# A change to a kernel

A Trainium2 kernel in raw Bass. Each change is traced through the code before it is run; then its result is given, and at the end why.

## The inputs

From the reference program:

~~~python
kernel_name = 'mk_conv_seq_d2_conv_nchw64_r2_2a6a9c'
~~~

The reference program's inputs, by name, type and shape:

~~~text
x: float32 [8, 32, 128, 128]
L0_conv_conv_w: float32 [72, 32]
L0_conv_bn_gamma: float32 [72]
L0_conv_bn_beta: float32 [72]
L0_conv_bn_mean: float32 [72]
L0_conv_bn_var: float32 [72]
L0_conv_lamb_l: float32 [32]
L0_conv_lamb_h: float32 [32]
L0_conv_inside_all: float32 [32, 1, 1]
L1_conv_w1: float32 [32, 32, 20, 20]
~~~

## The kernel

This version passes the check below. Parts that the changes do not touch are left out, as marked.

~~~python
from contextlib import ExitStack
import numpy as np
import concourse.bass as bass
from concourse import mybir
N, C, H = 8, 32, 128
MODES = 20
GROUPS, TAPS = 8, 9
J, Q, S = 4, 3, 2
SQ = S * Q
PLANE = SQ * MODES
HALFP = Q * MODES
HALF = 33
NW = 2 * HALF
NF = MODES + 1
TRIPLES = 12
BPAD = 32
REACH = 4
SLOTS = 12
EDGE = SLOTS - 1
LANES = MODES + 1
MAIN = EDGE * LANES
NTAB = MAIN + 9
FILTERS = GROUPS * TAPS
KROWS = 80
FREQ = ([2, 1, 0, 19, 18, 3, 4, 5, 15, 16, 17], [6, 7, 8, 12, 13, 14, 9, 10, 11, None, None])
FORWARD = ((2, -1), (5, 1), (0, 1), (6, 1))
MIRROR = ((2, 1), (10, -1), (5, -1), (8, -1))
DC_SLOT = 2
O_LT = 0
O_RU = O_LT + 2 * 64
O_BT = O_RU + 4 * 64
O_L = O_BT + N * N
O_EYE = O_L + 6 * 64
O_EX = O_EYE + 4 * C
O_TW = O_EX + J * PLANE
O_LH = O_TW + 2 * NW
O_TURN = O_LH + 3 * H
NC128 = O_TURN + S * Q * C
P_TAB = 0
P_OWN = 4 * NTAB
P_LH = P_OWN + 3 * C
P_BN = P_LH + 3 * C
NPAR = P_BN + 4
def frequency(s, j, q):
    a = min(Q * j + q, MODES // 2)
    return a if s == 0 else (MODES - a) % MODES
def column(s, b):
    return b if s == 0 else (MODES - b) % MODES
def channel_order():
    return np.array([2 * (g * 8 + t * 4 + i) + e for t in range(2) for g in range(2)
                     for e in range(2) for i in range(4)])
def gaussian():
    k = np.exp(-0.5 * np.arange(-REACH, REACH + 1, dtype=np.float32) ** 2)
    return (k / k.sum()).astype(np.float64)
def blur_matrix(n):
    k = gaussian()
    m = np.zeros((n, n))
    for o in range(n):
        for i in range(2 * REACH + 1):
            m[o, min(max(o + i - REACH, 0), n - 1)] += k[i]
    return m
def constants():
# ... lines 63 to 75 left out
    lt = np.tile(lt.reshape(H // 2, 2 * 64), (2, 1))
# ... lines 77 to 85 left out
    ru = np.tile(ru, (2, 1))
# ... lines 87 to 162 left out
    tw = np.tile(tw.reshape(2, 2 * BPAD, NW).transpose(1, 0, 2).reshape(2 * BPAD, 2 * NW), (2, 1))
# ... lines 164 to 178 left out
    for s in range(S):
        for q in range(Q):
            at = O_TURN + (s * Q + (q if s == 0 else Q - 1 - q)) * C
            wide[q * C:(q + 1) * C, at:at + C] = blur_matrix(C).T[:, order]
    narrow = np.zeros((KROWS, P_LH), np.float32)
    narrow[:, P_TAB:P_OWN] = tab.reshape(KROWS, -1)
    group = channel_order() // (C // GROUPS)
    narrow[:FILTERS, P_OWN:P_OWN + C] = (np.arange(FILTERS) // TAPS)[:, None] == group[None]
    narrow[FILTERS, P_OWN + C:P_OWN + 2 * C] = 1
    narrow[FILTERS + 1, P_OWN + 2 * C:P_LH] = -1
    return wide, narrow
def hartley_conv_kernel(nc, x, wide, narrow, conv_wt, mix_w, out):
    fp32 = mybir.dt.float32
    ALU = mybir.AluOpType
    ACT = mybir.ActivationFunctionType
    HC = C // 2
    RING = 3
    EARLY = 5
    NCOL = N + N - EARLY
    PER_BANK = 512 // (2 * J * NCOL)
    weight = blur_matrix(N)
    shared_at = np.cumsum(np.count_nonzero(weight[:, EARLY:], axis=1)).tolist()
    def view(ap, *dims):
        return bass.AP(tensor=ap.tensor, offset=ap.offset, ap=[ap.ap[0], *[list(d) for d in dims]])
    def from_(n, least):
        return not isinstance(n, int) or n >= least
    ctx = ExitStack()
    with ctx:
        def sb(name, shape):
            return ctx.enter_context(nc.sbuf_tensor(name, shape, fp32))
        def sem(name):
            return ctx.enter_context(nc.semaphore(name))
        x_ring = sb("x_ring", [128, RING, HC, 2, H])
        k_wide = sb("k_wide", [128, NC128])
        k_tab = sb("k_tab", [KROWS, NPAR])
        conv_sb = sb("conv_sb", [C, FILTERS])
        w_sb = sb("w_sb", [128, S * Q * MODES, C])
        y_sb = sb("y_sb", [128, 2, 8, 4, 32])
        spec = sb("spec", [128, 3, SLOTS, 32])
        prod = sb("prod", [128, 2, EDGE, LANES])
        edges = sb("edges", [128, 6, 32])
        edges_t = sb("edges_t", [128, 6, C])
        basis = sb("basis", [128, C])
        bn = sb("bn", [KROWS, 6])
        gain = sb("gain", [KROWS, 3, C])
        gmask = sb("gmask", [KROWS, C])
        lf = sb("lf", [96, 1])
        warm = sb("warm", [KROWS, 1])
        kb = sb("kb", [KROWS, C])
        parts = sb("parts", [128, 2, 3, HALFP])
# ... lines 229 to 236 left out
        ps = ctx.enter_context(nc.psum_tensor("ps", [128, 8, 512], fp32))
# ... lines 238 to 241 left out
        idle_ready, cleared = sem("idle_ready"), sem("cleared")
        s1_done, y_out, s2_done, spec_out = map(sem, ("s1_done", "y_out", "s2_done", "spec_out"))
        setup, root_done, logit_done, lf_done, kb_done, coef_done = map(
            sem, ("setup", "root_done", "logit_done", "lf_done", "kb_done", "coef_done"))
        edge_done, edges_out, prod_done, basis_done, basis_out, sums_done, parts_done = map(
            sem, ("edge_done", "edges_out", "prod_done", "basis_done", "basis_out", "sums_done", "parts_done"))
        spread_done, acc_done, placed, placed_act, placed_dve, share_step = map(
            sem, ("spread_done", "acc_done", "placed", "placed_act", "placed_dve", "share_step"))
        zeroed, mixin_dve, mixin_act, mix_done, mixed_act, mixed_dve = map(
            sem, ("zeroed", "mixin_dve", "mixin_act", "mix_done", "mixed_act", "mixed_dve"))
        gaps_zero, turned, modes_out, t_done, cols_act, cols_dve = map(
            sem, ("gaps_zero", "turned", "modes_out", "t_done", "cols_act", "cols_dve"))
        f_done, rows_act, rows_dve = map(sem, ("f_done", "rows_act", "rows_dve"))
        out_done = [sem(f"out_done{i}") for i in range(2)]
        B_Z, B_COEF, B_SMALL = 4, 6, 7
        AT_LOGIT, AT_BASIS, AT_SUM = 0, 16, 64
        B_T, B_F = 3, (5, 6, 7)
        B_TURN, B_MIX = 1, (0, 5, 6, 7)
        def const(offset, *dims):
            return view(k_wide[:, offset:offset + 1], *dims)
        block = ctx.enter_context(nc.Block())
        CHUNKS = [(s, r, 6 if s == 0 else 5) for s in range(3) for r in range(2)]
        PLACED = (1, 1, 2, 2, 3, 3)
        ROUND = 3
        @block.sync
        def _(sp):
            by_pair = x.rearrange("n (i e) (k r) w -> n (e k) i (r w)", e=2, r=2)
            def load(n, g):
                u = n % RING
                if n >= RING:
                    sp.wait_ge(s1_done, 2 * (n - RING) + g + 1)
                sp.dma_start(x_ring[:, u, 8 * g:8 * g + 8, :, :].rearrange("p i r w -> p i (r w)"),
                             by_pair[n, :, 8 * g:8 * g + 8, :]).then_inc(x_in[2 * u + g], 16)
# ... lines 275 to 277 left out
            sp.dma_start(k_tab[:, P_OWN:], narrow[:, P_OWN:]).then_inc(filter_in, 16)
            sp.dma_start(conv_sb[:, :], conv_wt).then_inc(filter_in, 16)
            load(1, 0)
            load(1, 1)
# ... lines 282 to 294 left out
            def store(n, u):
                for s in range(3):
                    sp.wait_ge(rows_act, n * ROUND + PLACED[2 * s])
                    sp.wait_ge(rows_dve, n * ROUND + PLACED[2 * s])
                    pairs = to_pair[bass.ds(n, 1), :, s:HC:3, :].rearrange("a q k e -> q (a k) e")
                    sp.dma_start(pairs, rows[:, u, s:HC:3, :, :].rearrange("q k r w -> q k (r w)")
                                 ).then_inc(out_done[u], 16)
# ... lines 302 to 309 left out
        def _(pe):
            def keep_busy(count):
                for _ in range(count):
                    nc.tensor.matmul(ps[:, 0, 0:256], idle[:, 0:128], idle[:, :], start=True, stop=True)
            def stage1(n, g):
                u = n % RING
                pe.wait_ge(x_in[2 * u + g], 16 * (n // RING + 1))
                if n > 0:
                    pe.wait_ge(y_out, 2 * (n - 1) + g + 1)
                for r in range(2):
                    for e in range(2):
                        rows_in = slice(64 * e, 64 * e + 64)
                        for t in range(2):
                            last = nc.tensor.matmul(ps[64 * t:64 * t + 64, 2 * g + e, :],
                                                    k_wide[rows_in, O_LT + 64 * r:O_LT + 64 * r + 64],
                                                    x_ring[rows_in, u, 8 * g + 4 * t:8 * g + 4 * t + 4, r, :],
                                                    start=(r == 0), stop=(r == 1))
                last.then_inc(s1_done, 1)
            def stage2(n, g):
                if n == 0 and g == 0:
                    pe.wait_ge(turn_in, 16)
                pe.wait_ge(y_out, 2 * n + g + 1)
                if n > 0 and g == 0:
                    pe.wait_ge(spec_out, n)
                for block_w in range(4):
                    for t in range(2):
                        rows_in = slice(64 * t, 64 * t + 64)
                        for half in range(2):
                            last = nc.tensor.matmul(
                                view(ps[64 * half:64 * half + 64, B_Z + t, 8 * g:8 * g + 1], (1, 8), (16, SLOTS)),
                                k_wide[rows_in, O_RU + 64 * block_w:O_RU + 64 * block_w + 64],
                                y_sb[rows_in, g, :, block_w, half * SLOTS:(half + 1) * SLOTS],
                                start=(block_w == 0), stop=(block_w == 3))
                last.then_inc(s2_done, 1)
            def logits(n):
                if n == 0:
                    pe.wait_ge(filter_in, 32)
                pe.wait_ge(spec_out, n + 1)
                if n > 0:
                    pe.wait_ge(parts_done, n if n < N - 2 else (n - 1))
                nc.tensor.matmul(ps[0:FILTERS, B_SMALL, AT_LOGIT:AT_LOGIT + 1], conv_sb[:, :],
                                 spec[0:C, n % 3, DC_SLOT, 0:1], start=True, stop=True).then_inc(logit_done, 1)
            def coefficients(n):
                if n == 0:
                    pe.wait_ge(table_in, 16)
                pe.wait_ge(kb_done, n + 1)
                if n > 0:
                    pe.wait_ge(prod_done, n)
                for quad in range(4):
                    last = nc.tensor.matmul(ps[32 * quad:32 * quad + 32, B_COEF, 0:NTAB], kb[:, :],
                                            k_tab[:, P_TAB + quad * NTAB:P_TAB + (quad + 1) * NTAB],
                                            start=True, stop=True)
                last.then_inc(coef_done, 1)
            def edge_sums(n):
                if n == 0:
                    pe.wait_ge(sums_in, 16)
                pe.wait_ge(edges_out, n + 1)
                if n >= N - 3:
                    pe.wait_ge(lf_done, min(n + 2, N))
                if n > 0:
                    pe.wait_ge(parts_done, n)
                for k in range(3):
                    for side in range(2):
                        i = 3 * side + k
                        last = nc.tensor.matmul(ps[64 * side:64 * side + 64, B_SMALL, AT_BASIS:AT_BASIS + C],
                                                const(O_L + 64 * i, (1, 64)), edges_t[:, i, :],
                                                start=(k == 0), stop=(k == 2))
                last.then_inc(basis_done, 1)
            def mode_sums(n):
                pe.wait_ge(prod_done, n + 1)
                pe.wait_ge(basis_out, n + 1)
                u = n % 2
                def out_at(j, lo, hi):
                    return ps[32 * j:32 * j + 32, B_SMALL, AT_SUM + lo:AT_SUM + hi]
                def plus_minus(half, sign):
                    return const(O_EYE + (half * 2 + sign) * C, (1, C))
                for j in range(J):
                    at, step = FORWARD[j]
                    nc.tensor.matmul(out_at(j, 0, PLANE), plus_minus(j // 2, 0),
                                     view(prod[:, u, at, 0:1], (0, 2), (step * LANES, Q), (1, MODES)),
                                     start=True, stop=False)
                for pl in range(2):
                    for j in range(J):
                        at, step = MIRROR[j]
                        nc.tensor.matmul(out_at(j, pl * HALFP, (pl + 1) * HALFP), plus_minus(j // 2, 1 - pl),
                                         view(prod[:, u, at, MODES:MODES + 1], (step * LANES, Q), (-1, MODES)),
                                         start=False, stop=False)
                for j in range(J):
                    last = nc.tensor.matmul(out_at(j, 0, PLANE), basis[:, :], const(O_EX + j * PLANE, (1, PLANE)),
                                            start=False, stop=True)
                last.then_inc(sums_done, 1)
            pe.wait_ge(idle_ready, 1)
            keep_busy(6)
            pe.wait_ge(tables_in, 16)
            for n in range(N):
                stage1(n, 0)
                if n > 2:
                    edge_sums(n - 3)
                if n > 0:
                    stage2(n - 1, 1)
                if n > 2:
                    mode_sums(n - 3)
                stage1(n, 1)
                if n > 1:
                    logits(n - 2)
                stage2(n, 0)
                if n > 1:
                    coefficients(n - 2)
            logits(N - 2)
            stage2(N - 1, 1)
            edge_sums(N - 3)
            coefficients(N - 2)
            mode_sums(N - 3)
            logits(N - 1)
            edge_sums(N - 2)
            coefficients(N - 1)
            mode_sums(N - 2)
            edge_sums(N - 1)
            mode_sums(N - 1)
            pe.wait_ge(rest_in, 16)
            keep_busy(2)
            for half in weights_in:
                pe.wait_ge(half, 16)
            pe.wait_ge(mixin_dve, 1)
            pe.wait_ge(mixin_act, 1)
            pe.wait_ge(placed, N - EARLY)
            pe.wait_ge(placed_dve, 1)
            pe.wait_ge(placed_act, 1)
            for b in range(MODES):
                at = (b % PER_BANK) * 2 * J * NCOL
                for q in range(Q):
                    for s in range(S):
                        last = nc.tensor.matmul(
                            view(ps[q * C:(q + 1) * C, B_MIX[b // PER_BANK], at:at + 1], (1, 2 * J * NCOL)),
                            w_sb[:, (s * Q + q) * MODES + b, :],
                            mixin[:, q * MODES + b, :, 1 - s:3 - s, :], start=(s == 0), stop=(s == 1))
                if b % PER_BANK == PER_BANK - 1 or b == MODES - 1:
                    last.then_inc(mix_done, 1)
            def turn(n):
                if shared_at[n] > 0:
# ... lines 450 to 452 left out
                for s in range(S):
                    for j in range(J):
                        here = [q for q in range(Q) if (Q * j + q <= MODES // 2 if s == 0
                                                        else 0 < Q * j + q < MODES // 2)]
                        a = Q * j + here[0] if s == 0 else MODES - (Q * j + here[-1])
                        first = here[0] if s == 0 else Q - 1 - here[-1]
                        for quad in range(4):
                            to = (a + quad % 2) * HC
                            at = O_TURN + (s * Q + first) * C + quad // 2 * HC
                            last = nc.tensor.matmul(
                                ps[32 * quad:32 * quad + 32, B_TURN + n % 2, to:to + len(here) * HC],
                                mixed[:, n, s * J + j, :],
                                view(k_wide[0:Q * C, at:at + 1], (C, len(here)), (1, HC)), start=True, stop=True)
                last.then_inc(turned, 1)
            def await_modes(n):
                pe.wait_ge(modes_out, n + 1)
                if from_(n, 1):
                    pe.wait_ge(cols_act, n)
                    pe.wait_ge(cols_dve, n)
            def to_columns(n, u):
                for t in range(TRIPLES // 2):
                    for g in range(2):
                        rows_in = slice(64 * g, 64 * g + 64)
                        for p in range(2):
                            last = nc.tensor.matmul(ps[64 * p:64 * p + 64, B_T + g, t * NW:(t + 1) * NW],
                                                    modes[rows_in, u, 3 * t * NF:3 * t * NF + 64],
                                                    k_wide[rows_in, O_TW + p * NW:O_TW + (p + 1) * NW],
                                                    start=True, stop=True)
                last.then_inc(t_done, 1)
            def to_rows(n, u, part, next_columns=False):
                if part == 0:
                    pe.wait_ge(cols_act, n + 1)
                    pe.wait_ge(cols_dve, n + 1)
                for k in range(3 * part, 3 * part + 3):
                    s, r, nt = CHUNKS[k]
                    if k >= 3:
                        pe.wait_ge(rows_dve if k % 2 == 0 else rows_act, n * ROUND + PLACED[k - 3])
                    elif from_(n, 1):
                        pe.wait_ge(rows_dve if k % 2 == 0 else rows_act, (n - 1) * ROUND + PLACED[k + 3])
                    if k == 2 and next_columns:
                        await_modes(n + 1)
                    for g in range(2):
                        last = nc.tensor.matmul(ps[64 * g:64 * g + 64, B_F[k % 3], 0:nt * NW],
                                                const(O_LH + s * H + r * H // 2, (1, H // 2)),
                                                cols[:, u, 6 * g:6 * g + nt, :], start=True, stop=True)
                    last.then_inc(f_done, 1)
            pe.wait_ge(gaps_zero, 1)
            pe.wait_ge(mixed_dve, 2)
# ... lines 501 to 506 left out
            for n in range(N):
# ... lines 508 to 512 left out
                to_rows(n, n % 2, 1)
        def place_modes(copy, u):
            return copy(view(modes[:, u, 0:1], (NF, HC), (1, NF)), view(ps[:, B_TURN + u, 0:1], (1, HC), (HC, NF)))
        def place_rows(copy, k, u):
            s, r, nt = CHUNKS[k]
            return copy(view(rows[:, u, s, r, 0:1], (3 * 2 * H, nt), (H - HALF, 2), (1, HALF)),
                        view(ps[:, B_F[k % 3], 0:1], (NW, nt), (HALF, 2), (1, HALF)))
        def unmix(copy, bank):
            b0, nb = bank * PER_BANK, min(PER_BANK, MODES - bank * PER_BANK)
            step = 2 * J * NCOL
            copy(view(mixed[:, 0, 0, b0:b0 + 1], (BPAD, J), (S * J * BPAD, NCOL), (1, nb)),
                 view(ps[0:Q * C, B_MIX[bank], 0:1], (2 * NCOL, J), (1, NCOL), (step, nb)))
            skip = 0
            if bank == 0:
                skip = 1
                copy(view(mixed[:, 0, J, 0:1], (BPAD, J), (S * J * BPAD, NCOL)),
                     view(ps[0:Q * C, B_MIX[bank], NCOL:NCOL + 1], (2 * NCOL, J), (1, NCOL)))
            first, at = MODES - b0 - skip, NCOL + skip * step
            return copy(view(mixed[:, 0, J, first:first + 1], (BPAD, J), (S * J * BPAD, NCOL), (-1, nb - skip)),
                        view(ps[0:Q * C, B_MIX[bank], at:at + 1], (2 * NCOL, J), (1, NCOL), (step, nb - skip)))
        def place_sums(j):
            part = slice(C * j, C * j + C)
            return nc.vector.tensor_copy(
                view(mixin[part, 0, j, 0, 0:1], (NCOL, 2), (J * 3 * NCOL, Q * MODES), (1, N)),
                view(acc[part, 0, 0:1], (Q * MODES, 2), (1, Q * MODES), (PLANE, N)))
        def place_minus_odd(j):
            part = slice(C * j, C * j + C)
            return nc.scalar.mul(view(mixin[part, 0, j, 2, 0:1], (J * 3 * NCOL, Q * MODES), (1, N)),
                                 view(acc[part, 0, 0:1], (1, Q * MODES), (PLANE, N)), -1.0)
        def place_raw(copy, n, j):
            part, at = slice(C * j, C * j + C), N + n - EARLY
            return copy(view(mixin[part, 0, j, 0, at:at + 1], (NCOL, 3), (J * 3 * NCOL, HALFP)),
                        parts[part, n % 2, :, :])
        @block.scalar
        def _(act):
            act.dma_start(k_wide[:, O_LT:O_RU], wide[:, O_LT:O_RU]).then_inc(tables_in, 16)
            def filters(n):
                act.wait_ge(logit_done, n + 1)
                nc.scalar.activation(lf[0:FILTERS, :], ps[0:FILTERS, B_SMALL, AT_LOGIT:AT_LOGIT + 1], ACT.Tanh,
                                     bias=bn[0:FILTERS, 5:6], scale=bn[0:FILTERS, 4:5]).then_inc(lf_done, 1)
                act.wait_ge(lf_done, n + 1)
                if n > 0:
                    act.wait_ge(coef_done, n)
                nc.scalar.mul(kb[:, :], gmask[:, :], lf[0:KROWS, :]).then_inc(kb_done, 1)
            def keep_basis(n):
                act.wait_ge(basis_done, n + 1)
                if n > 0:
                    act.wait_ge(sums_done, n)
                nc.scalar.copy(basis[:, :], ps[:, B_SMALL, AT_BASIS:AT_BASIS + C]).then_inc(basis_out, 1)
            def keep_parts(n):
                act.wait_ge(sums_done, n + 1)
                if 1 < n:
                    act.wait_ge(acc_done, min(n - 1, EARLY))
                if n - 2 >= EARLY:
                    act.wait_ge(placed, n - 1 - EARLY)
                done = nc.scalar.copy(view(parts[:, n % 2, 0, 0:1], (1, PLANE)),
                                      ps[:, B_SMALL, AT_SUM:AT_SUM + PLANE])
                if n >= EARLY:
                    done = nc.scalar.mul(parts[:, n % 2, 2, :], ps[:, B_SMALL, AT_SUM:AT_SUM + HALFP], -1.0)
                done.then_inc(parts_done, 1)
            act.wait_ge(setup, 1)
            nc.scalar.activation(bn[:, 1:2], bn[:, 0:1], ACT.Sqrt).then_inc(root_done, 1)
            act.wait_ge(root_done, 1)
            nc.scalar.activation(warm[:, :], bn[:, 1:2], ACT.Tanh)
            act.wait_ge(setup, 4)
            for n in range(N - 3):
                if n > 0:
                    keep_basis(n - 1)
                    keep_parts(n - 1)
                filters(n)
            keep_basis(N - 4)
            keep_parts(N - 4)
            filters(N - 3)
            filters(N - 2)
            keep_basis(N - 3)
            act.wait_ge(acc_done, EARLY)
            act.wait_ge(zeroed, 2)
            place_minus_odd(0)
            keep_parts(N - 3)
            filters(N - 1)
            keep_basis(N - 2)
            place_minus_odd(1)
            keep_parts(N - 2)
            keep_basis(N - 1)
            place_minus_odd(2)
            keep_parts(N - 1)
            place_minus_odd(3).then_inc(mixin_act, 1)
            act.wait_ge(parts_done, N)
            place_raw(nc.scalar.copy, N - 1, 0)
            place_raw(nc.scalar.copy, N - 1, 1).then_inc(placed_act, 1)
            for i in range(2):
                act.wait_ge(mix_done, 2 * i + 1)
                unmix(nc.scalar.copy, 2 * i).then_inc(mixed_act, 1)
            def modes_step(n, u):
                act.wait_ge(turned, n + 1)
                if from_(n, 2):
                    act.wait_ge(t_done, n - 1)
                place_modes(nc.scalar.copy, u).then_inc(modes_out, 1)
            def cols_step(n, u):
                act.wait_ge(t_done, n + 1)
                nc.scalar.copy(cols[:, u, 0:6, :], ps[:, B_T, 0:6 * NW]).then_inc(cols_act, 1)
            def rows_step(n, u, it, chunks):
                if from_(it, 1) and chunks[0] < 3:
                    act.wait_ge(out_done[u], it * 48)
                for k in chunks:
                    act.wait_ge(f_done, n * 6 + k + 1)
                    place_rows(nc.scalar.copy, k, u).then_inc(
                        rows_act, 1)
            def write_step(n, u, it):
                rows_step(n, u, it, (0, 2))
                cols_step(n + 1, 1 - u)
                modes_step(n + 2, u)
                rows_step(n, u, it, (4,))
# ... lines 626 to 638 left out
        def _(dve):
            tt = nc.vector.tensor_tensor
            nc.vector.memset(idle[:, :], 0.5).then_inc(idle_ready, 1)
            nc.vector.memset(lf[:, :], 1.0)
            nc.vector.memset(edges[:, :, :], 0.0).then_inc(cleared, 1)
            def turn_rows(n, g):
                dve.wait_ge(s1_done, 2 * n + g + 1)
                if n > 0:
                    dve.wait_ge(s2_done, 2 * (n - 1) + g + 1)
                nc.vector.transpose(view(y_sb[:, g, 0, 0, 0:1], (1, 1024)),
                                    view(ps[:, 2 * g, 0:1], (1, 1024))).then_inc(y_out, 1)
            def turn_columns(n):
                dve.wait_ge(s2_done, 2 * n + 2)
                if n > 2:
                    dve.wait_ge(prod_done, n - 2)
                nc.vector.transpose(view(spec[:, n % 3, 0, 0:1], (1, SLOTS * 32)),
                                    view(ps[:, B_Z, 0:1], (16, SLOTS), (512, 2), (1, 16))).then_inc(spec_out, 1)
            def products(n):
                u, v = n % 2, n % 3
                dve.wait_ge(coef_done, n + 1)
                dve.wait_ge(spec_out, n + 1)
                if n > 0:
                    dve.wait_ge(edges_out, n)
                else:
                    dve.wait_ge(cleared, 1)
                tt(edges[:, 0:3, 0:LANES + 2], view(spec[:, v, EDGE, 0:1], (0, 3), (1, LANES + 2)),
                   view(ps[:, B_COEF, MAIN:MAIN + 1], (1, 3), (0, LANES + 2)), ALU.mult)
                tt(view(edges[:, 3, 0:1], (32, 3), (EDGE, 2), (1, EDGE)),
                   view(spec[:, v, 0, LANES:LANES + 1], (0, 3), (1, 2), (32, EDGE)),
                   view(ps[:, B_COEF, MAIN + 3:MAIN + 4], (1, 3), (3, 2), (0, EDGE)), ALU.mult).then_inc(edge_done, 1)
                dve.wait_ge(edge_done, n + 1)
                if n > 0:
                    dve.wait_ge(basis_done, n)
                nc.vector.transpose(view(edges_t[:, 0, 0:1], (1, 6 * 32)),
                                    view(edges[:, 0, 0:1], (1, 6 * 32))).then_inc(edges_out, 1)
                if n > 1:
                    dve.wait_ge(sums_done, n - 1)
                tt(prod[:, u, :, :], spec[:, v, 0:EDGE, 0:LANES],
                   view(ps[:, B_COEF, 0:1], (LANES, EDGE), (1, LANES)), ALU.mult).then_inc(prod_done, 1)
            turn_rows(0, 0)
            turn_rows(0, 1)
            dve.wait_ge(filter_in, 32)
            def bn_at(i):
                return k_tab[:, P_BN + i:P_BN + i + 1]
            def row_of(i):
                return k_tab[:, P_LH + i * C:P_LH + (i + 1) * C]
            def own(i):
                return k_tab[:, P_OWN + i * C:P_OWN + (i + 1) * C]
            nc.vector.tensor_scalar(bn[:, 0:1], bn_at(3), 1e-5, None, ALU.add).then_inc(setup, 1)
            nc.vector.scalar_tensor_tensor(gain[:, 0, :], row_of(2), 1.0, row_of(0), op0=ALU.add, op1=ALU.mult)
            tt(gain[:, 1, :], row_of(2), row_of(0), ALU.mult)
            nc.vector.scalar_tensor_tensor(gain[:, 2, :], row_of(1), 1.0, own(1), op0=ALU.add,
                                           op1=ALU.mult).then_inc(setup, 1)
            dve.wait_ge(setup, 2)
            tt(gain[:, 0, :], gain[:, 0, :], own(0), ALU.mult)
            tt(gain[:, 1, :], gain[:, 1, :], own(2), ALU.mult)
            dve.wait_ge(root_done, 1)
            nc.vector.reciprocal(bn[:, 2:3], bn[:, 1:2]).then_inc(setup, 1)
            dve.wait_ge(setup, 3)
            tt(bn[:, 3:4], bn[:, 2:3], bn_at(0), ALU.mult)
            tt(gmask[:, :], gain[:, 0, :], gain[:, 1, :], ALU.add).then_inc(cleared, 1)
            dve.wait_ge(cleared, 2)
            tt(gmask[:, :], gmask[:, :], gain[:, 2, :], ALU.add)
            nc.vector.tensor_scalar(bn[:, 4:5], bn[:, 3:4], 1.0 / (H * H), None, ALU.mult)
            tt(bn[:, 0:1], bn[:, 3:4], bn_at(2), ALU.mult).then_inc(cleared, 1)
            dve.wait_ge(cleared, 3)
            tt(bn[:, 5:6], bn_at(1), bn[:, 0:1], ALU.subtract).then_inc(setup, 1)
            for n in range(1, N):
                turn_rows(n, 0)
                turn_columns(n - 1)
                turn_rows(n, 1)
                if n > 1:
                    products(n - 2)
            turn_columns(N - 1)
            products(N - 2)
            dve.wait_ge(acc_done, EARLY)
            dve.wait_ge(zeroed, 2)
            place_sums(0)
            products(N - 1)
            place_sums(1)
            place_sums(2)
            place_sums(3).then_inc(mixin_dve, 1)
            dve.wait_ge(parts_done, N)
            place_raw(nc.vector.tensor_copy, N - 1, 2).then_inc(placed_dve, 1)
            for quad in range(4):
                at = NF - 1 if quad % 2 == 0 else 0
                last = nc.vector.memset(ps[32 * quad:32 * quad + 32, B_TURN:B_TURN + 2, at * HC:at * HC + HC], 0.0)
            last.then_inc(gaps_zero, 1)
            for i in range(2):
                dve.wait_ge(mix_done, 2 * i + 2)
                unmix(nc.vector.tensor_copy, 2 * i + 1).then_inc(mixed_dve, 1)
            dve.wait_ge(mixed_dve, 2)
            dve.wait_ge(mixed_act, 2)
            steps = [0]
            def add_shares(n):
                for k in range(EARLY, N):
                    if weight[n, k]:
                        if steps[0]:
                            dve.wait_ge(share_step, steps[0])
                        steps[0] += 1
                        nc.vector.scalar_tensor_tensor(
                            mixed[:, n, :, 0:MODES], mixed[:, N + k - EARLY, :, 0:MODES], float(weight[n, k]),
                            mixed[:, n, :, 0:MODES], op0=ALU.mult, op1=ALU.add).then_inc(share_step, 1)
            def cols_step(n, u):
                dve.wait_ge(t_done, n + 1)
                nc.vector.tensor_copy(cols[:, u, 6:TRIPLES, :],
                                      ps[:, B_T + 1, 0:(TRIPLES - 6) * NW]).then_inc(cols_dve, 1)
            def rows_step(n, u, it, chunks):
                if from_(it, 1) and chunks[0] < 3:
                    dve.wait_ge(out_done[u], it * 48)
                for k in chunks:
                    dve.wait_ge(f_done, n * 6 + k + 1)
                    place_rows(nc.vector.tensor_copy, k, u).then_inc(
                        rows_dve, 1)
            add_shares(0)
# ... lines 754 to 756 left out
            for n in range(N):
# ... lines 758 to 762 left out
                rows_step(n, n % 2, n // 2, (3, 5))
        @block.gpsimd
        def _(pool):
            tt = nc.gpsimd.tensor_tensor
            nc.gpsimd.memset(mixin[:, :, :, :, :], 0.0)
            nc.gpsimd.memset(mixed[:, :, :, :], 0.0).then_inc(zeroed, 1)
            nc.gpsimd.memset(modes[:, :, :], 0.0)
            nc.gpsimd.memset(rows[:, :, :, :, :], 0.0).then_inc(zeroed, 1)
            pool.wait_ge(sums_in, 16)
            def spread_step(n):
                pool.wait_ge(parts_done, n + 1)
                lo = max(n - REACH, 0)
                src = view(parts[:, n % 2, 0, 0:1], (0, N - lo), (1, PLANE))
                weight = const(O_BT + n * N + lo, (1, N - lo), (0, PLANE))
                if n == 0:
                    tt(acc[:, :, :], src, weight, ALU.mult).then_inc(acc_done, 1)
                    return
                pool.wait_ge(acc_done, n)
                tt(spread[:, lo:, :], src, weight, ALU.mult).then_inc(spread_done, 1)
                pool.wait_ge(spread_done, n)
                tt(acc[:, lo:, :], acc[:, lo:, :], spread[:, lo:, :], ALU.add).then_inc(acc_done, 1)
            for n in range(EARLY):
                spread_step(n)
            pool.wait_ge(zeroed, 2)
            for n in range(EARLY, N):
                pool.wait_ge(parts_done, n + 1)
                for j in (range(J) if n < N - 1 else (J - 1,)):
                    last = place_raw(nc.gpsimd.tensor_copy, n, j)
                last.then_inc(placed, 1)
def kernel(**inputs):
    import concourse.bacc as bacc
    from concourse.bass_utils import run_bass_kernel_spmd
    wide, narrow = constants()
    order = channel_order()
    w1 = np.asarray(inputs["L1_conv_w1"])[order]
    a_at = np.array([[[frequency(s, j, q) for q in range(Q)] for s in range(S)] for j in range(J)])
    b_at = np.array([[column(s, b) for b in range(MODES)] for s in range(S)])
    mix_w = w1[:, :, a_at[:, :, :, None], b_at[None, :, None, :]]
    mix_w = mix_w.transpose(2, 0, 3, 4, 5, 1).reshape(J * C, S * Q * MODES, C)
    mix_w = np.ascontiguousarray(mix_w)
    def per_channel(a):
        return np.broadcast_to(np.asarray(a).reshape(C)[order], (KROWS, C))
    def per_filter(a):
        a = np.asarray(a).reshape(FILTERS, 1)
        return np.concatenate([a, a[:KROWS - FILTERS]], 0)
    narrow = np.concatenate(
        [narrow] + [per_channel(inputs[f"L0_conv_{k}"]) for k in ("lamb_l", "lamb_h", "inside_all")]
        + [per_filter(inputs[f"L0_conv_bn_{k}"]) for k in ("gamma", "beta", "mean", "var")], 1)
    arrays = {
        "x": np.ascontiguousarray(inputs["x"]),
        "wide": wide,
        "narrow": np.ascontiguousarray(narrow, dtype=np.float32),
        "conv_wt": np.ascontiguousarray(np.asarray(inputs["L0_conv_conv_w"]).T[order]),
        "mix_w": mix_w,
    }
    nc = bacc.Bacc("TRN2", target_bir_lowering=False, num_devices=1)
    args = [nc.dram_tensor(k, a.shape, mybir.dt.from_np(a.dtype), kind="ExternalInput").ap()
            for k, a in arrays.items()]
    out = nc.dram_tensor("out", (N, C, H, H), mybir.dt.float32, kind="ExternalOutput").ap()
    hartley_conv_kernel(nc, *args, out)
    result = run_bass_kernel_spmd(nc, [arrays], core_ids=[0])
    return result.results[0]["out"]
~~~

## The check

Each version is built for the chip and then run in the instruction-level simulator with its race detector on. The run must end, and the outputs must be finite and agree with the reference within bounds. A version can fail by a data race, a semaphore race, a deadlock, NaN or inf, wrong values, a read of memory that it has not written, or a refusal by the build. The simulator fills memory that was never written with NaN and refuses most reads of bytes that still belong to an earlier tile.

## Change 1, to the kernel above

~~~diff
--- before.py
+++ after.py
@@ -193,7 +193,7 @@
     ACT = mybir.ActivationFunctionType
     HC = C // 2
     RING = 3
-    EARLY = 5
+    EARLY = 4
     NCOL = N + N - EARLY
     PER_BANK = 512 // (2 * J * NCOL)
     weight = blur_matrix(N)
@@ -255,6 +255,8 @@
         out_done = [sem(f"out_done{i}") for i in range(2)]
         B_Z, B_COEF, B_SMALL = 4, 6, 7
         AT_LOGIT, AT_BASIS, AT_SUM = 0, 16, 64
+        SMALL = [B_SMALL] * (N - 3) + [0, B_SMALL, 2]
+        COEF = [B_COEF] * (N - 2) + [1, B_COEF]
         B_T, B_F = 3, (5, 6, 7)
         B_TURN, B_MIX = 1, (0, 5, 6, 7)
         def const(offset, *dims):
@@ -345,18 +347,28 @@
                 if n == 0:
                     pe.wait_ge(filter_in, 32)
                 pe.wait_ge(spec_out, n + 1)
-                if n > 0:
-                    pe.wait_ge(parts_done, n if n < N - 2 else (n - 1))
-                nc.tensor.matmul(ps[0:FILTERS, B_SMALL, AT_LOGIT:AT_LOGIT + 1], conv_sb[:, :],
+                if n == N - 3:
+                    pe.wait_ge(y_out, 2 * N - 1)
+                elif n == N - 2:
+                    pe.wait_ge(parts_done, N - 3)
+                elif n == N - 1:
+                    pe.wait_ge(y_out, 2 * N)
+                elif n > 0:
+                    pe.wait_ge(parts_done, n)
+                nc.tensor.matmul(ps[0:FILTERS, SMALL[n], AT_LOGIT:AT_LOGIT + 1], conv_sb[:, :],
                                  spec[0:C, n % 3, DC_SLOT, 0:1], start=True, stop=True).then_inc(logit_done, 1)
             def coefficients(n):
                 if n == 0:
                     pe.wait_ge(table_in, 16)
                 pe.wait_ge(kb_done, n + 1)
-                if n > 0:
+                if n == N - 2:
+                    pe.wait_ge(y_out, 2 * N - 1)
+                elif n == N - 1:
+                    pe.wait_ge(prod_done, N - 2)
+                elif n > 0:
                     pe.wait_ge(prod_done, n)
                 for quad in range(4):
-                    last = nc.tensor.matmul(ps[32 * quad:32 * quad + 32, B_COEF, 0:NTAB], kb[:, :],
+                    last = nc.tensor.matmul(ps[32 * quad:32 * quad + 32, COEF[n], 0:NTAB], kb[:, :],
                                             k_tab[:, P_TAB + quad * NTAB:P_TAB + (quad + 1) * NTAB],
                                             start=True, stop=True)
                 last.then_inc(coef_done, 1)
@@ -364,14 +376,12 @@
                 if n == 0:
                     pe.wait_ge(sums_in, 16)
                 pe.wait_ge(edges_out, n + 1)
-                if n >= N - 3:
-                    pe.wait_ge(lf_done, min(n + 2, N))
-                if n > 0:
+                if 0 < n < N - 3:
                     pe.wait_ge(parts_done, n)
                 for k in range(3):
                     for side in range(2):
                         i = 3 * side + k
-                        last = nc.tensor.matmul(ps[64 * side:64 * side + 64, B_SMALL, AT_BASIS:AT_BASIS + C],
+                        last = nc.tensor.matmul(ps[64 * side:64 * side + 64, SMALL[n], AT_BASIS:AT_BASIS + C],
                                                 const(O_L + 64 * i, (1, 64)), edges_t[:, i, :],
                                                 start=(k == 0), stop=(k == 2))
                 last.then_inc(basis_done, 1)
@@ -380,7 +390,7 @@
                 pe.wait_ge(basis_out, n + 1)
                 u = n % 2
                 def out_at(j, lo, hi):
-                    return ps[32 * j:32 * j + 32, B_SMALL, AT_SUM + lo:AT_SUM + hi]
+                    return ps[32 * j:32 * j + 32, SMALL[n], AT_SUM + lo:AT_SUM + hi]
                 def plus_minus(half, sign):
                     return const(O_EYE + (half * 2 + sign) * C, (1, C))
                 for j in range(J):
@@ -409,30 +419,37 @@
                     stage2(n - 1, 1)
                 if n > 2:
                     mode_sums(n - 3)
+                if n == N - 1:
+                    break
                 stage1(n, 1)
                 if n > 1:
                     logits(n - 2)
                 stage2(n, 0)
                 if n > 1:
                     coefficients(n - 2)
+            logits(N - 3)
+            stage1(N - 1, 1)
             logits(N - 2)
+            coefficients(N - 3)
+            stage2(N - 1, 0)
             stage2(N - 1, 1)
+            coefficients(N - 2)
             edge_sums(N - 3)
-            coefficients(N - 2)
+            logits(N - 1)
             mode_sums(N - 3)
-            logits(N - 1)
+            coefficients(N - 1)
             edge_sums(N - 2)
-            coefficients(N - 1)
             mode_sums(N - 2)
             edge_sums(N - 1)
             mode_sums(N - 1)
             pe.wait_ge(rest_in, 16)
+            pe.wait_ge(parts_done, N - 2)
             keep_busy(2)
             for half in weights_in:
                 pe.wait_ge(half, 16)
             pe.wait_ge(mixin_dve, 1)
             pe.wait_ge(mixin_act, 1)
-            pe.wait_ge(placed, N - EARLY)
+            pe.wait_ge(placed, N - 1 - EARLY)
             pe.wait_ge(placed_dve, 1)
             pe.wait_ge(placed_act, 1)
             for b in range(MODES):
@@ -530,9 +547,9 @@
             first, at = MODES - b0 - skip, NCOL + skip * step
             return copy(view(mixed[:, 0, J, first:first + 1], (BPAD, J), (S * J * BPAD, NCOL), (-1, nb - skip)),
                         view(ps[0:Q * C, B_MIX[bank], at:at + 1], (2 * NCOL, J), (1, NCOL), (step, nb - skip)))
-        def place_sums(j):
+        def place_sums(copy, j):
             part = slice(C * j, C * j + C)
-            return nc.vector.tensor_copy(
+            return copy(
                 view(mixin[part, 0, j, 0, 0:1], (NCOL, 2), (J * 3 * NCOL, Q * MODES), (1, N)),
                 view(acc[part, 0, 0:1], (Q * MODES, 2), (1, Q * MODES), (PLANE, N)))
         def place_minus_odd(j):
@@ -548,7 +565,9 @@
             act.dma_start(k_wide[:, O_LT:O_RU], wide[:, O_LT:O_RU]).then_inc(tables_in, 16)
             def filters(n):
                 act.wait_ge(logit_done, n + 1)
-                nc.scalar.activation(lf[0:FILTERS, :], ps[0:FILTERS, B_SMALL, AT_LOGIT:AT_LOGIT + 1], ACT.Tanh,
+                if n > 0:
+                    act.wait_ge(kb_done, n)
+                nc.scalar.activation(lf[0:FILTERS, :], ps[0:FILTERS, SMALL[n], AT_LOGIT:AT_LOGIT + 1], ACT.Tanh,
                                      bias=bn[0:FILTERS, 5:6], scale=bn[0:FILTERS, 4:5]).then_inc(lf_done, 1)
                 act.wait_ge(lf_done, n + 1)
                 if n > 0:
@@ -558,7 +577,7 @@
                 act.wait_ge(basis_done, n + 1)
                 if n > 0:
                     act.wait_ge(sums_done, n)
-                nc.scalar.copy(basis[:, :], ps[:, B_SMALL, AT_BASIS:AT_BASIS + C]).then_inc(basis_out, 1)
+                nc.scalar.copy(basis[:, :], ps[:, SMALL[n], AT_BASIS:AT_BASIS + C]).then_inc(basis_out, 1)
             def keep_parts(n):
                 act.wait_ge(sums_done, n + 1)
                 if 1 < n:
@@ -566,9 +585,9 @@
                 if n - 2 >= EARLY:
                     act.wait_ge(placed, n - 1 - EARLY)
                 done = nc.scalar.copy(view(parts[:, n % 2, 0, 0:1], (1, PLANE)),
-                                      ps[:, B_SMALL, AT_SUM:AT_SUM + PLANE])
+                                      ps[:, SMALL[n], AT_SUM:AT_SUM + PLANE])
                 if n >= EARLY:
-                    done = nc.scalar.mul(parts[:, n % 2, 2, :], ps[:, B_SMALL, AT_SUM:AT_SUM + HALFP], -1.0)
+                    done = nc.scalar.mul(parts[:, n % 2, 2, :], ps[:, SMALL[n], AT_SUM:AT_SUM + HALFP], -1.0)
                 done.then_inc(parts_done, 1)
             act.wait_ge(setup, 1)
             nc.scalar.activation(bn[:, 1:2], bn[:, 0:1], ACT.Sqrt).then_inc(root_done, 1)
@@ -580,23 +599,23 @@
                     keep_basis(n - 1)
                     keep_parts(n - 1)
                 filters(n)
-            keep_basis(N - 4)
-            keep_parts(N - 4)
-            filters(N - 3)
-            filters(N - 2)
-            keep_basis(N - 3)
             act.wait_ge(acc_done, EARLY)
             act.wait_ge(zeroed, 2)
             place_minus_odd(0)
+            keep_basis(N - 4)
+            place_minus_odd(1)
+            keep_parts(N - 4)
+            filters(N - 3)
+            place_minus_odd(2)
+            filters(N - 2)
+            place_minus_odd(3).then_inc(mixin_act, 1)
+            keep_basis(N - 3)
+            filters(N - 1)
             keep_parts(N - 3)
-            filters(N - 1)
             keep_basis(N - 2)
-            place_minus_odd(1)
             keep_parts(N - 2)
             keep_basis(N - 1)
-            place_minus_odd(2)
             keep_parts(N - 1)
-            place_minus_odd(3).then_inc(mixin_act, 1)
             act.wait_ge(parts_done, N)
             place_raw(nc.scalar.copy, N - 1, 0)
             place_raw(nc.scalar.copy, N - 1, 1).then_inc(placed_act, 1)
@@ -662,10 +681,10 @@
                 else:
                     dve.wait_ge(cleared, 1)
                 tt(edges[:, 0:3, 0:LANES + 2], view(spec[:, v, EDGE, 0:1], (0, 3), (1, LANES + 2)),
-                   view(ps[:, B_COEF, MAIN:MAIN + 1], (1, 3), (0, LANES + 2)), ALU.mult)
+                   view(ps[:, COEF[n], MAIN:MAIN + 1], (1, 3), (0, LANES + 2)), ALU.mult)
                 tt(view(edges[:, 3, 0:1], (32, 3), (EDGE, 2), (1, EDGE)),
                    view(spec[:, v, 0, LANES:LANES + 1], (0, 3), (1, 2), (32, EDGE)),
-                   view(ps[:, B_COEF, MAIN + 3:MAIN + 4], (1, 3), (3, 2), (0, EDGE)), ALU.mult).then_inc(edge_done, 1)
+                   view(ps[:, COEF[n], MAIN + 3:MAIN + 4], (1, 3), (3, 2), (0, EDGE)), ALU.mult).then_inc(edge_done, 1)
                 dve.wait_ge(edge_done, n + 1)
                 if n > 0:
                     dve.wait_ge(basis_done, n)
@@ -674,7 +693,7 @@
                 if n > 1:
                     dve.wait_ge(sums_done, n - 1)
                 tt(prod[:, u, :, :], spec[:, v, 0:EDGE, 0:LANES],
-                   view(ps[:, B_COEF, 0:1], (LANES, EDGE), (1, LANES)), ALU.mult).then_inc(prod_done, 1)
+                   view(ps[:, COEF[n], 0:1], (LANES, EDGE), (1, LANES)), ALU.mult).then_inc(prod_done, 1)
             turn_rows(0, 0)
             turn_rows(0, 1)
             dve.wait_ge(filter_in, 32)
@@ -706,20 +725,23 @@
             for n in range(1, N):
                 turn_rows(n, 0)
                 turn_columns(n - 1)
+                if n == N - 1:
+                    dve.wait_ge(acc_done, EARLY)
+                    dve.wait_ge(zeroed, 2)
+                    place_sums(nc.vector.tensor_copy, 0)
+                    place_sums(nc.vector.tensor_copy, 1).then_inc(mixin_dve, 1)
                 turn_rows(n, 1)
                 if n > 1:
                     products(n - 2)
             turn_columns(N - 1)
             products(N - 2)
-            dve.wait_ge(acc_done, EARLY)
-            dve.wait_ge(zeroed, 2)
-            place_sums(0)
             products(N - 1)
-            place_sums(1)
-            place_sums(2)
-            place_sums(3).then_inc(mixin_dve, 1)
+            dve.wait_ge(parts_done, N - 1)
+            place_raw(nc.vector.tensor_copy, N - 2, 0)
+            place_raw(nc.vector.tensor_copy, N - 2, 1)
             dve.wait_ge(parts_done, N)
-            place_raw(nc.vector.tensor_copy, N - 1, 2).then_inc(placed_dve, 1)
+            place_raw(nc.vector.tensor_copy, N - 1, 2)
+            place_raw(nc.vector.tensor_copy, N - 1, 3).then_inc(placed_dve, 1)
             for quad in range(4):
                 at = NF - 1 if quad % 2 == 0 else 0
                 last = nc.vector.memset(ps[32 * quad:32 * quad + 32, B_TURN:B_TURN + 2, at * HC:at * HC + HC], 0.0)
@@ -784,11 +806,15 @@
             for n in range(EARLY):
                 spread_step(n)
             pool.wait_ge(zeroed, 2)
-            for n in range(EARLY, N):
+            pool.wait_ge(acc_done, EARLY)
+            place_sums(nc.gpsimd.tensor_copy, 2)
+            for n in range(EARLY, N - 1):
                 pool.wait_ge(parts_done, n + 1)
-                for j in (range(J) if n < N - 1 else (J - 1,)):
+                for j in (range(J) if n < N - 2 else range(2, J)):
                     last = place_raw(nc.gpsimd.tensor_copy, n, j)
                 last.then_inc(placed, 1)
+                if n == EARLY:
+                    place_sums(nc.gpsimd.tensor_copy, 3)
 def kernel(**inputs):
     import concourse.bacc as bacc
     from concourse.bass_utils import run_bass_kernel_spmd
~~~

### Trace

**1. The diff, in order.**
- `EARLY` 5→4. `NCOL` = 12 and `PER_BANK` = 512//96 = 5.
- New `SMALL` = banks [7,7,7,7,7,0,7,2]; new `COEF` = [6,6,6,6,6,6,1,6].
- `logits`, `coefficients`: new banks and waits. `edge_sums`: `lf_done` wait removed, `parts_done` kept only for 0<n<5. `mode_sums`: bank.
- PE tail reordered, with `break` at n=7; `parts_done` 6 before `keep_busy(2)`; `placed` target 3.
- `place_sums` takes `copy`. `filters` adds `kb_done` n.
- ACT tail reordered, with all `place_minus_odd` calls earlier.
- DVE: `place_sums` 0,1 moved into n=7; raw copies for (6,0), (6,1), (7,2), (7,3).
- Pool: `place_sums` 2,3; raw copies for n=4..6.

**2. Shapes.** The mix uses 4 banks of 5 modes, and 5·96 = 480 ≤ 512 columns. Raw columns are `N + n - EARLY` = 8..11 for n=4..7, inside 12. `add_shares` reads the same 8..11. The declarations of `mixin` and `mixed` are left out; the strides in the views give 60·4·3·NCOL and NCOL·8·32 words. Growth is 2880+1024 bytes on roughly 190 KB in all, against about 208 KiB, so it is small.

**3. Do the shares stay aligned?** `shared_at` and `add_shares` both use `EARLY`. `weight[0,4]` is nonzero and now counted, so `shared_at[0]` = 1 and `add_shares(0)` makes one step, after DVE waits on `mixed_dve` and `mixed_act` at 2. The body under `if shared_at[n] > 0` is left out, but its condition is now true for n=0. The accumulator receives n=0..3 and the raw columns receive 4..7: every input is counted once.

**4. `logits(5)` into bank 0.** The bank held `stage1(7,0)`, read by `turn_rows(7,0)`, which gives `y_out` 15. The wait `y_out, 2 * N - 1` is 15. The old data is consumed.

**5. `logits(6)` into bank 7.** The last reader there is `keep_parts(4)`, `parts_done` 5; the wait is N-3 = 5. `filters(4)` and `keep_basis(4)` precede it on ACT, a strict FIFO. Closed.

**6. `coefficients(6)` into bank 1.** `turn_rows(7,0)` read banks 0 and 1, and `y_out` 15 covers it. `coefficients(7)` returns to bank 6, last read by `products(5)`, and `prod_done` 6 covers that. `coefficients(5)` waits `prod_done` 5.

**7. `logits(7)` into bank 2.** `turn_rows(7,1)` reads banks 2 and 3 and gives `y_out` 16, which is the wait.

**8. Does the removed `lf_done` wait leave an ACT read against a PE write in one bank?** The Trainium skill's PSUM page calls that a collision even at different columns.
- `edge_sums(5)`, bank 0: PE already passed `kb_done` 6 in `coefficients(5)`, and `filters(5)` issues `kb` only after its own `lf_done` 6.
- `edge_sums(6)`, bank 7: `kb_done` 7 was passed in `coefficients(6)`, `parts_done` 5 in `logits(6)`.
- `edge_sums(7)`, bank 2: `kb_done` 8 was passed in `coefficients(7)`.
- `edge_sums(4)`: `kb_done` 5 and `parts_done` 4.

Each read is finished before its write.

**9. `mode_sums` 5, 6, 7.** Each waits `basis_out` n+1, so `keep_basis` has read that bank. No other start matmul enters bank 0, 7 or 2 during the corresponding group: between `mode_sums(5)` and its evacuation PE writes banks 6 and 7 only, then 2. `keep_busy(2)` writes bank 0 after `parts_done` 6, which is `keep_parts(5)`.

**10. Late banks.** The mix uses 0, 5, 6, 7. Bank 5 was read by `turn_columns(7)`: `spec_out` 8 was passed in `logits(7)`. Bank 6: `prod_done` 8 in `mode_sums(7)`. Bank 7: `placed_act` follows `parts_done` 8. The DVE memset of banks 1 and 2 follows `parts_done` 8, after the ACT read of bank 2; bank 1's reader finished at `prod_done` 7, which `mode_sums(6)` waits for ahead of `parts_done` 8, and its writer finished at `coef_done` 7.

**11. SBUF reuse.** `lf` is rewritten after `kb_done` n. `kb` waits `coef_done` n. `basis` waits `sums_done` n. `edges_t` waits `basis_done` n. `prod` waits `sums_done` n-1. `spec` slot 1 for n=7 waits `prod_done` 5. These still match, since each counter keeps the order n=0..7.

**12. `parts` slots.** `keep_parts(4)` waits `acc_done` 3 and `keep_parts(5)` waits min(4,4) = 4, covering spreads 2 and 3. `keep_parts(6)` waits `placed` 1 (n=4) and `keep_parts(7)` waits `placed` 2 (n=5). Part 6, slot 0, is not overwritten, so DVE may read it late. The third plane is written for n≥4, before each raw read.

**13. Raw coverage.** n=4,5: Pool j=0..3. n=6: Pool 2,3 and DVE 0,1 after `parts_done` 7. n=7: ACT 0,1 and DVE 2,3 after `parts_done` 8. Pool gives three `placed` increments; PE waits for 3.

**14. Is Pool's `place_sums(3)` covered for PE?** It has no increment, but is issued after `placed` 1 and before the raw copies of n=5 and n=6. Each Q7 core finishes its share before starting the next instruction, and completion needs all eight cores, so `placed` 3 covers it; `place_sums(2)` comes earlier still. Both follow Pool's own waits `zeroed` 2 and `acc_done` 4. The operands are in SBUF, with 32 partitions and three free dims, and the copy keeps its dtype. DVE's two copies end in `mixin_dve`; ACT's four end in `mixin_act`. The zero memsets precede them all through `zeroed` 2. Planes 0,1 and plane 2 are disjoint bytes.

**15. Deadlock?** ACT's and DVE's `acc_done` 4 need `parts_done` 4: `keep_parts(3)`, in ACT's loop at n=4, fed by `mode_sums(3)` in PE iteration 6. That needs nothing from DVE's n=7. Then `turn_rows(7,0)` releases `logits(5)`. `keep_basis(4)`, `mode_sums(4)` and `keep_parts(4)` release `logits(6)`, whose `spec_out` 7 needs `stage2(6,1)`. `filters(5)` → `coefficients(5)` → `products(5)`; `filters(6)` → `coefficients(6)`.

**16. Rest of the chain.** `edge_sums(5)` needs `edges_out` 6 from `products(5)`. `turn_columns(7)` needs `s2_done` 16, issued by PE before `coefficients(6)`, and releases `logits(7)`. `products(6)` needs `basis_done` 6, already issued. ACT does `keep_basis(5)`, then `filters(7)`, which needs `logit_done` 8 and `coef_done` 7; PE issues both before `mode_sums(5)`. `keep_parts(5)` follows, then `edge_sums(6)`, `products(7)` (`basis_done` 7, `sums_done` 6), and the last sums. No cycle appears.

**17. Weighing.** No fault was found. The riskiest new access is `edge_sums(5)` writing bank 0 without `lf_done`; `pe.wait_ge(kb_done, n + 1)` in the earlier `coefficients(5)` closes it. The left-out declarations and the turn wait remain unseen. The forecast is a pass.

Verdict before the run: it passes the check (chance of passing: 87 in 100).

### Result

The version passed the check. It also gave the right result on a Trainium2 chip.

## Why change 1 passed

A near version failed with a data race:

~~~text
RaceCondition: Single-core race (core 0)
WRITE(lf) without proper synchronization with prior op READ(lf) which is Activation instruction #28, but this WRITE is only synchronized with Activation instructions through #27.
Prior Instruction I-1745 : ACT Activation wait:S[coef_done]>=5 out=[dt.float32@kb_set:[[32, 80], [1, 32]]] in=[dt.float32@gmask_set:[[32, 80], [1, 32]], 0, dt.float32@lf_set:[[1, 80], [1, 1]], 0] func=ActivationFunctionType.Identity  update:S[kb_done]++1
[cut]
~~~

From that version to this one:

~~~diff
--- before.py
+++ after.py
@@ -566,4 +566,6 @@
             def filters(n):
                 act.wait_ge(logit_done, n + 1)
+                if n > 0:
+                    act.wait_ge(kb_done, n)
                 nc.scalar.activation(lf[0:FILTERS, :], ps[0:FILTERS, SMALL[n], AT_LOGIT:AT_LOGIT + 1], ACT.Tanh,
                                      bias=bn[0:FILTERS, 5:6], scale=bn[0:FILTERS, 4:5]).then_inc(lf_done, 1)
~~~

The most fragile spot is `lf`. `filters(n)` writes it with the Tanh activation and then reads it in the `kb` multiply. The next `filters` overwrites it.

In the old order PE ran `logits(5)`, `coefficients(5)`, then `logits(6)`. `coefficients(5)` waits `kb_done` 6, so `logit_done` 7 already implied that the `lf` read of `filters(5)` was over. The change puts `logits(N - 2)` ahead of `coefficients(N - 3)`. That logit still waits, as before, for `parts_done` 5 and `spec_out` 7, and neither covers `kb_done` 6.

The added `act.wait_ge(kb_done, n)` restores the order: `filters(6)` waits for 6 before its Tanh.

The near version lacks only that wait and its `if n > 0:`. Its message names the prior read as the multiply with `wait:S[coef_done]>=5` and `update:S[kb_done]++1`, which is `filters(5)`. The unsynchronized write is the Tanh of `filters(6)`: the only later write of `lf` is in `filters(7)`, and its `logit_done` 8 comes after `coefficients(6)` has waited for `kb_done` 7. Instruction #27 is likely the Tanh of `filters(5)`, reached through `lf_done`.

The rule behind the message: between two compute instructions, a write needs a wait that covers the earlier read, or an explicit drain, even on one engine. The Trainium skill calls ScalarE's queue strict FIFO. The near version on a chip: not run.

The trace in hindsight. The forecast was right. Step 11 decided it: "`lf` is rewritten after `kb_done` n" names the wait that the near version lacks. It does not say that the reordering made that line necessary, and step 17 put the greatest risk elsewhere, on `edge_sums(5)` in bank 0. Step 2's total of roughly 190 KB rests partly on left-out declarations, and step 3 touches the left-out wait in `turn`. The result settles both doubts for this version, and the chip run also gave the right values.

To carry over. When matmuls are reordered on one engine, list what each semaphore increment used to imply through earlier waits there. Check that every single-buffered operand on another engine, such as `lf`, still has a wait between its last read and its next write.
